# A change to a kernel

A Trainium2 kernel in raw Bass. Each change is traced through the code before it is run; then its result is given, and at the end why.

## The inputs

The reference program's inputs, by name, type and shape:

~~~text
x: float32 [32, 32, 512]
ctx_1024: float32 [32, 257, 512]
mask_1x1xSxS2_ik0: int32 [1, 1, 32, 257]
L0_xattn_Wq: float32 [512, 512]
L0_xattn_bq: float32 [512]
L0_xattn_Wk: float32 [512, 512]
L0_xattn_bk: float32 [512]
L0_xattn_Wv: float32 [512, 512]
L0_xattn_bv: float32 [512]
L0_xattn_Wo: float32 [512, 512]
L0_xattn_bo: float32 [512]
L0_attn_Wq: float32 [512, 512]
L0_attn_bq: float32 [512]
L0_attn_Wk: float32 [512, 512]
L0_attn_bk: float32 [512]
L0_attn_Wv: float32 [512, 512]
L0_attn_bv: float32 [512]
L0_ffn_W1: float32 [8, 512, 2048]
L0_ffn_W2: float32 [8, 2048, 512]
L0_ffn_Wg: float32 [512, 8]
L0_ffn_bg: float32 [8]
~~~

## The kernel

This version passes the check below. Parts that the changes do not touch are left out, as marked.

~~~python
from contextlib import ExitStack
from itertools import count
import concourse.bass as bass
from concourse import mybir
F32 = mybir.dt.float32
F16 = mybir.dt.float16
I32 = mybir.dt.int32
U32 = mybir.dt.uint32
ALU = mybir.AluOpType
ACT = mybir.ActivationFunctionType
AX_X = mybir.AxisListType.X
P = 128
B, S, D = 32, 32, 512
# ... lines 14 to 16 left out
KC = D // P
HC = P // DK
T = B * S
NT = T // P
# ... lines 21 to 28 left out
P_BLOCKS = 2 * KC * LM // P + 1
E, FF = 8, 2048
# ... lines 31 to 37 stand in the diff
EPS = 1e-5
SX = 2.0 ** 8
# ... lines 40 to 44 left out
S2 = 2.0 ** 7
SH = 2.0 ** 3
NEG = -1e30
ISD = 1.0 / (float(DK) ** 0.5)
def perceiver_block(nc, i, out):
    ctx = ExitStack()
    with ctx:
# ... lines 52 to 55 left out
        banks = [ctx.enter_context(nc.psum_tensor(f"bank{n}", [P, 512], F32)) for n in range(8)]
        BA, BB, BC, BD, BE, BF, BG, BH = banks
# ... lines 58 to 64 left out
        H_BANKS = (BA, BB, BE, BF)
# ... lines 66 to 71 left out
        def view(off, shape, dt, parts=P):
# ... lines 73 to 85 left out
            def take(self, shape, dt, parts=P):
                v = view(self.at, shape, dt, parts)
                self.at += -(-size(shape, dt) // 32) * 32
                assert self.at <= self.end, (self.at, self.end)
                return v
        keep = Region(0, 28 * KB)
# ... lines 92 to 113 left out
        perm = keep.take([NT, CAP], F16)
        slot_iota = keep.take([CAP], F32)
# ... lines 116 to 118 left out
        wg_hl = [keep.take([KC, E], F16) for _ in range(2)]
        bg_bc = keep.take([E], F32)
        rank_order = keep.take([E], F32)
        tok_ids = keep.take([NT, 2], F16)
        own_ids = keep.take([NT, E, 2], F16)
        own_rank = keep.take([NT], F32)
        id_offset = keep.take([2], F32)
        logits, is_max, score, slot_of = (keep.take([NT, E], F32) for _ in range(4))
# ... lines 127 to 132 stand in the diff
        quarter_offset = keep.take([2], F32)
        ab_stage = keep.take([2, 2, 4], F32)
        ab_sd = keep.take([2, 2, 4], F32)
        ab = [keep.take([2, 2, 4], F16) for _ in range(2)]
        xa = Region(28 * KB, 204 * KB)
        q_off = xa.at
        qT = [xa.take([KC, T], F16) for _ in range(2)]
        wk_off = xa.at
        wk = [xa.take([KC, D], F16) for _ in range(2)]
        wv = [xa.take([KC, D], F16) for _ in range(2)]
        wo_off = xa.at
        wo = [xa.take([KC, D], F16) for _ in range(2)]
        attT = [xa.take([KC, T], F16) for _ in range(2)]
# ... lines 146 to 197 left out
        dft = [fa.take([2, 2, NF], F16) for _ in range(2)]
        idft = fa.take([KC, NF], F32)
        wf_off = fa.at
        wf = [[fa.take([KC, D], F16) for _ in range(2)] for _ in range(3)]
        assert fa.at <= kT_off
        spec_off = fa.at
        spec = [[fa.take([KC, D], F32) for _ in range(2)] for _ in range(3)]
        after_spec = fa.at
        prod = view(dft_off, [2, D], F32)
        PW = KC * 512
        PIECE = 8 * KB
# ... lines 209 to 214 stand in the diff
            return k % 4 if is_first(n) else k
        def piece_landed(n, k):
            if is_first(n):
# ... lines 218 to 229 left out
        hid_hl = [ea.take([FC, CAP], F16) for _ in range(2)]
        hid_f = [ea.take([2, CAP], F32) for _ in range(4)]
        xs = ea.take([2, KC, CAP], F16)
        x_rows = [ea.take([2 * D], F16), ea.take([2 * D], F16, parts=CB)]
        y_rows = [ea.take([D], F32), ea.take([P], F32)]
        x2_rows = [ea.take([D], F32), ea.take([P], F32)]
# ... lines 236 to 242 left out
        products unbound irfft_ps x2_done chain_dve chain_pool pool_waits
# ... lines 244 to 263 left out
        def _(sp):
# ... lines 265 to 310 left out
            for m in range(STEPS):
# ... lines 312 to 314 left out
                if m == 1:
                    sp.wait_ge(s["q_lo"], 2 * KC)
                    load_mixing(1)
                    load_mixing(2)
# ... lines 319 to 325 stand in the diff
                    sp.wait_ge(s["w_lo"], 2 + n)
                    sp.wait_ge(s["wt_lo"], 6)
# ... lines 328 to 354 left out
            for k in range(PIECES):
                if k < 4:
                    sp.wait_ge(s["e_lo"], k + 5)
                if k == 4:
# ... lines 359 to 371 stand in the diff
                        expert_pieces(r * E + e, e)
        @block.gpsimd
        def _(pool):
            g = nc.gpsimd
            def power(n):
                ts = slice(LN_GROUPS[n][0], LN_GROUPS[n][-1] + 1)
# ... lines 378 to 395 left out
            def last_keys(m, b):
# ... lines 397 to 399 left out
                g.tensor_tensor(p_last_f[:, js], sm[:, js, LM], recip[:, js], ALU.mult).then_inc(s["last_f32"], 1)
# ... lines 401 to 482 left out
            def l2_lo(t):
                pool.wait_ge(s["l2_hi"], t + 1)
                g.tensor_tensor(l2_tile(1, t), l2_f[:, t, :], l2_tile(0, t), ALU.subtract).then_inc(s["l2_lo"], 1)
# ... lines 486 to 493 left out
            power(6)
            out_rows = (out.rearrange("b q d -> (b q) d"), out.rearrange("b q (j d) -> (b q j) d", d=P))
# ... lines 496 to 511 stand in the diff
            def expert(n, e):
# ... lines 513 to 524 stand in the diff
            def round_(r, first=False):
# ... lines 526 to 532 stand in the diff
            pool.wait_ge(s["l2_stored"], 64)
            round_(0, True)
# ... lines 535 to 545 stand in the diff
            def hi(dst, src, scale):
                return a.activation(dst, src, ACT.Copy, scale=scale)
            def weight_hi(dst, src, landed):
                act.wait_ge(s[landed], 16)
                hi(dst[0], src, SW).then_inc(s["w_hi"], 1)
            def tokens_hi(dst, base, half):
                for t in range(half * HT, (half + 1) * HT):
                    act.wait_ge(s["tr_ps"], base + t + 1)
                    hi(dst(0, t), TR_BANKS[t % 4][:].rearrange("p (c x) -> p c x", c=KC), SX
# ... lines 555 to 559 left out
            def v_first(t):
                act.wait_ge(s["proj_ps"], KC + t + 1)
                hi(v_hl[0][:, t, :], FIRST_PROJ[KC + t][:], 1.0 / SW).then_inc(s["proj_hi"], 1)
# ... lines 563 to 574 left out
            def p_hi(m, b):
                act.wait_ge(s["recip_done"], m * 2 + 1 + b)
                for j in range(b * KC, b * KC + KC):
                    hi(p_hl[0][b][:, j - b * KC, :], sm[:, j, 0:LM], recip[:, j:j + 1]).then_inc(s["p_hi"], 1)
            def first_step():
                for k in range(KC):
                    act.wait_ge(s[f"first_landed{k}"], 32)
                    hi(wk[0][:, k], wk_stage[:, k], SW).then_inc(s["first_hi"], 1)
                    hi(ctx_hl[0][0][:, k], ctx_stage[0][:, k], SX).then_inc(s["first_hi" if k < KC - 1 else "split_hi"], 1)
# ... lines 584 to 591 left out
                hi(ctxl[0], ctxl_stage, SX).then_inc(s["ctxl_split"], 1)
# ... lines 593 to 596 left out
                hi(ctx_hl[1][0], ctx_stage[1], SX).then_inc(s["split_hi"], 1)
# ... lines 598 to 600 left out
                hi(ab[0], ab_sd, SW).then_inc(s["ab_split"], 1)
# ... lines 602 to 606 left out
                hi(vlast[0], BC[:, 0:P], 1.0 / SW).then_inc(s["last_hi"], 1)
# ... lines 608 to 612 left out
                for rows in (B, 2 * B):
                    hi(vl_cur[rows:rows + 1].rearrange("p (b c) x -> p b c x", b=PB),
                       bv_stage[rows:rows + 1].unsqueeze(1).broadcast_to((1, PB, KC, P)), SX).then_inc(s["bv_hi"], 1)
# ... lines 616 to 624 left out
            def mixing_weights_hi(k, n):
# ... lines 626 to 628 left out
                hi(wt[k][n][0], (wt_a[k], wt_sum)[n], SW).then_inc(s["wt_hi"], 1)
# ... lines 630 to 633 left out
            def fold_hi(n):
                act.wait_ge(s["fold_ps"], n + 1)
                hi(wf[n // KC][0][:, n % KC, :], FOLD_BANKS[n % 4][:], SF / (SW * SW)).then_inc(s["fold_hi"], 1)
            def step(st, par, landed, cur=True, nxt=True, mixing=None):
# ... lines 638 to 646 left out
                def v_hi(t):
                    if cur:
                        act.wait_ge(s["proj_ps"], n0 + 5 + t)
                        hi(v_hl[0][:, t, :], proj_bank(KC + t)[:], 1.0 / SW).then_inc(s["proj_hi"], 1)
                    else:
                        fold_hi(8 + t)
                def attention_hi():
                    act.wait_ge(s["pv_ps"], st * 2)
                    hi(att_st[0], pv_rows, 1.0 / SP_).then_inc(s["pv_hi"], 1)
# ... lines 656 to 661 left out
                if nxt:
                    act.wait_ge(s[f"ctx_landed{1 - par}"], landed)
                    hi(ctx_hl[1 - par][0], ctx_stage[1 - par], SX).then_inc(s["split_hi"], 1)
# ... lines 665 to 668 left out
                if st - 2 in OUT_STEPS:
                    n = OUT_STEPS.index(st - 2)
                    act.wait_ge(s[f"wo_landed{n}"], 16)
                    hi(wo[0][:, 2 * n:2 * n + 2], wo_stage, SW).then_inc(s["w_hi"], 1)
# ... lines 673 to 693 left out
            hi(dft_bias, BG[:, 0:KC * 4].rearrange("p (c m) -> p c m", c=KC), 1.0 / (SW * SW)).then_inc(s["abias_done"], 1)
            def piece_hi(n, k):
                at = piece_stage(n, k)
                act.wait_ge(s[f"e_landed{at}"], piece_landed(n, k))
                hi(w_hl[k][0], e_stage[at], SG if k < 4 else S2).then_inc(s["e_hi"], 1)
            tokens_hi(ln1T_tile, NT, 0)
            act.wait_ge(s["abias_done"], 1)
            def l2_split(t):
# ... lines 702 to 705 left out
                hi(l2_tile(0, t), l2_f[:, t, :], 1.0).then_inc(s["l2_hi"], 1)
            def gate_transpose_out(t):
                act.wait_ge(s["lt_ps"], t + 1)
                a.activation(l2T[:, t].rearrange("p h c x -> p (h c x)"), (BG, BH)[t % 2][:].bitcast(F16), ACT.Copy
                             ).then_inc(s["lt_done"], 1)
            for n, (m, c, half) in enumerate(SPEC_ORDER):
# ... lines 712 to 714 left out
                a.activation(spec[m][half][:, c, :], (BC, BD)[n % 2][:], ACT.Identity,
                             bias=dft_bias[:, c, m:m + 1], scale=1.0 / (SX * SF)).then_inc(s["spec_done"], 1)
# ... lines 717 to 723 stand in the diff
                        l2_split(t)
            act.wait_ge(s["unbound"], 2)
# ... lines 726 to 737 left out
            gate_transpose_out(HT + 2)
            gate_transpose_out(HT + 3)
# ... lines 740 to 752 stand in the diff
                        piece_hi(n, PIECES - 2)
                    elif k == 2:
                        piece_hi(n, PIECES - 1)
                    elif nxt and k % 2 and k > 1:
                        piece_hi(n + 1, k // 2 - 1)
                if nxt:
                    piece_hi(n + 1, 3)
                    act.wait_ge(s["y_ps"], n * 2 + 1)
                    piece_hi(n + 1, 4)
# ... lines 762 to 769 stand in the diff
            with act.If(act.value_load(more_rounds[0:1, 0:1], min_val=0, max_val=1) > 0):
                with act.Fori(1, ROUNDS) as r:
                    act.wait_ge(s["y_ps"], r * (2 * E))
# ... lines 773 to 776 left out
        def _(dve):
            v = nc.vector
            chain = count(1)
            def lo(dst, src, scale, h):
                return v.scalar_tensor_tensor(dst, src, scale, h, ALU.mult, ALU.subtract)
            def variances(ts, scale=1.0):
                for t in ts:
                    last = v.bn_aggr(mean_var[:, t, :], stats[:, t, :])
                last.then_inc(s["chain_dve"], 1)
                dve.wait_ge(s["chain_dve"], next(chain))
                v.tensor_scalar(var_eps[:, ts[0]:ts[-1] + 1], mean_var[:, ts[0]:ts[-1] + 1, 1], EPS, scale, ALU.add,
                                ALU.mult).then_inc(s["ln_var"], 1)
            def normalise(n, dst):
                dve.wait_ge(s["ln_rstd"], n + 1)
                for t in LN_GROUPS[n]:
                    v.tensor_scalar(dst[:, t, :], x_tok[:, t, :], mean_var[:, t, 0:1], rstd[:, t:t + 1],
                                    ALU.subtract, ALU.mult).then_inc(s["ln_out"], 1)
# ... lines 794 to 801 left out
            def token_stats(half):
# ... lines 803 to 805 left out
                last.then_inc(s["chain_dve"], 1)
                dve.wait_ge(s["chain_dve"], next(chain))
# ... lines 808 to 815 left out
            def query_lo(n):
# ... lines 817 to 819 left out
                v.tensor_tensor(qT[1][:, c, cols], q_f[n % 2], qT[0][:, c, cols], ALU.subtract).then_inc(s["q_lo"], 1)
            def scores(st, j):
                bank = SCORE_BANKS[j % 4]
                dve.wait_ge(s["s_ps"], st * PAIRS + j + 1)
                v.scalar_tensor_tensor(sm[:, j, :], bank[:, 0:L], bank[:, L:L + 1], mask_bias,
                                       ALU.add, ALU.add).then_inc(s["s_free"], 1)
            def maxima(st, b):
                js = slice(b * KC, b * KC + KC)
                dve.wait_ge(s["s_free"], st * PAIRS + 4 + 4 * b)
                v.reduce_max(row_max[:, js], sm[:, js, :], AX_X).then_inc(s["s_max"], 1)
# ... lines 830 to 845 left out
            def first_step():
# ... lines 847 to 860 left out
                v.tensor_scalar(bq_scaled, bq_col, SX, None, ALU.mult).then_inc(s["bq_done"], 1)
                k_bias = [kT[n][:, :, :, L] for n in range(2)]
                bk_all = bk_col.unsqueeze(2).broadcast_to((P, KC, PB))
                v.tensor_scalar(k_bias[0], bk_all, SK, None, ALU.mult).then_inc(s["chain_dve"], 1)
                dve.wait_ge(s["chain_dve"], next(chain))
# ... lines 866 to 879 left out
                v.tensor_tensor(ab_sd[:, 1], ab_stage[:, 0], ab_stage[:, 1], ALU.subtract).then_inc(s["ab_split"], 1)
# ... lines 881 to 891 left out
                lo(vlast[1], BC[:, 0:P], 1.0 / SW, vlast[0]).then_inc(s["last_lo"], 1)
# ... lines 893 to 905 left out
                lo(own, bv_stage[rows].unsqueeze(1).broadcast_to((1, PB, KC, P)), SX, own).then_inc(s["bv_lo"], 1)
# ... lines 907 to 917 left out
            def add_bias(n):
                dve.wait_ge(s["bias_landed"], 16)
                v.tensor_tensor(x_tok[:, n], x_tok[:, n], bias_tile, ALU.add).then_inc(s["x_biased"], 1)
            def weight_sums(k):
                dve.wait_ge(s[f"wt_landed{k}"], 16)
                v.tensor_tensor(wt_sum, wt_a[k], wt_b[k], ALU.add).then_inc(s["wt_sums"], 1)
                dve.wait_ge(s["wt_sums"], 2 * k + 1)
                v.tensor_tensor(wt_b[k], wt_a[k], wt_b[k], ALU.subtract).then_inc(s["wt_sums"], 1)
            def weight_half_sums(k):
                dve.wait_ge(s["wt_sums"], 2 * k + 2)
                for n, (dst, z) in enumerate(((wt_a[k], wt_sum), (wt_sum, wt_b[k]))):
# ... lines 929 to 931 left out
                    v.tensor_tensor(dst[:, 1], z[:, 0], z[:, 1], ALU.subtract).then_inc(s["wt_halves"], 1)
# ... lines 933 to 1007 left out
            def x1(t):
                dve.wait_ge(s["wo_ps"], t + 1)
                v.scalar_tensor_tensor(x_tok[:, t, :], (BE, BF, BA, BB)[t % 4][:], 1.0 / (SX * SW), x_tok[:, t, :],
                                       ALU.mult, ALU.add).then_inc(s["x1_done"], 1)
# ... lines 1012 to 1016 left out
            last.then_inc(s["chain_dve"], 1)
            dve.wait_ge(s["chain_dve"], next(chain))
# ... lines 1019 to 1025 left out
            last.then_inc(s["chain_dve"], 1)
            dve.wait_ge(s["chain_dve"], next(chain))
            variances(LN_GROUPS[3])
            normalise(3, xhat1)
            def piece_lo(n, k):
                dve.wait_ge(s["e_hi"], n * 8 + k + 1)
                lo(w_hl[k][1], e_stage[piece_stage(n, k)], SG if k < 4 else S2, w_hl[k][0]).then_inc(s["e_lo"], 1)
            rr, ii, ri, ir = (bind_sums[:, n] for n in range(4))
            a1, a2, b2 = (lhs_bind[:, n] for n in range(3))
            def bind(half, parity):
# ... lines 1036 to 1040 left out
                v.tensor_tensor(prod, k_, v_, ALU.mult).then_inc(s["products"], 1)
                dve.wait_ge(s["products"], done + 1)
                v.reduce_sum(bind_sums[:, 0:2, parity, bs], by_batch, AX_X).then_inc(s["products"], 1)
                dve.wait_ge(s["products"], done + 2)
                v.tensor_tensor(prod[:, 0], k_[:, 0], v_[:, 1], ALU.mult)
                v.tensor_tensor(prod[:, 1], k_[:, 1], v_[:, 0], ALU.mult).then_inc(s["products"], 1)
                dve.wait_ge(s["products"], done + 3)
                v.reduce_sum(bind_sums[:, 2:4, parity, bs], by_batch, AX_X).then_inc(s["products"], 1)
# ... lines 1049 to 1053 left out
                if parity == 0:
                    last.then_inc(s["chain_dve"], 1)
                    dve.wait_ge(s["chain_dve"], next(chain))
# ... lines 1057 to 1060 left out
                last.then_inc(s["chain_dve"], 1)
                dve.wait_ge(s["chain_dve"], next(chain))
            def unbind(half, parity):
# ... lines 1064 to 1066 left out
                def part(m, r):
# ... lines 1068 to 1079 left out
            def x2(t):
# ... lines 1081 to 1084 left out
                v.tensor_tensor(both, both, even.unsqueeze(1).broadcast_to((P, 2, NF)), ALU.add
                                ).then_inc(s["chain_dve"], 1)
                dve.wait_ge(s["chain_dve"], next(chain))
                v.tensor_tensor(both[:, 0], both[:, 0], odd, ALU.add)
                v.tensor_tensor(both[:, 1], both[:, 1], odd, ALU.subtract).then_inc(s["x2_done"], 1)
                dve.wait_ge(s["x2_done"], t + 1)
                return v.bn_stats(stats[:, t, :], x_tok[:, t, :])
            def l2_lo(t):
                dve.wait_ge(s["l2_hi"], t + 1)
                v.tensor_tensor(l2_tile(1, t), l2_f[:, t, :], l2_tile(0, t), ALU.subtract).then_inc(s["l2_lo"], 1)
# ... lines 1095 to 1105 left out
            last.then_inc(s["chain_dve"], 1)
            dve.wait_ge(s["chain_dve"], next(chain))
# ... lines 1108 to 1114 left out
            for n, (t, u) in ((5, LN_GROUPS[5]), (6, LN_GROUPS[6])):
                x2(t)
                x2(u).then_inc(s["chain_dve"], 1)
                dve.wait_ge(s["chain_dve"], next(chain))
                variances((t, u), SX ** -2)
                if n == 5:
                    dve.wait_ge(s["ln_rstd"], n + 1)
                    v.scalar_tensor_tensor(shift[:, t:u + 1], mean_var[:, t:u + 1, 0], -1.0, rstd[:, t:u + 1],
                                           ALU.mult, ALU.mult).then_inc(s["l2_shift"], 1)
# ... lines 1124 to 1128 left out
            def by_tile(z):
                return z.unsqueeze(1).broadcast_to((P, NT, E))
            def by_expert(z):
                return z.unsqueeze(2).broadcast_to((P, NT, E))
            dve.wait_ge(s["logits_ps"], 1)
            v.scalar_tensor_tensor(
                logits, BC[:, 0:NT * E].rearrange("p (t e) -> p t e", e=E), 1.0 / (SX * SG), by_tile(bg_bc),
                ALU.mult, ALU.add).then_inc(s["chain_dve"], 1)
            dve.wait_ge(s["chain_dve"], next(chain))
            v.reduce_max(top, logits, AX_X).then_inc(s["chain_dve"], 1)
            dve.wait_ge(s["chain_dve"], next(chain))
            v.tensor_tensor(is_max, logits, by_expert(top), ALU.is_equal).then_inc(s["chain_dve"], 1)
            dve.wait_ge(s["chain_dve"], next(chain))
            v.tensor_tensor(score, is_max, by_tile(rank_order), ALU.mult).then_inc(s["chain_dve"], 1)
            dve.wait_ge(s["chain_dve"], next(chain))
            v.reduce_max(top2, score, AX_X).then_inc(s["chain_dve"], 1)
# ... lines 1145 to 1152 stand in the diff
            dve.wait_ge(s["chain_dve"], next(chain))
            v.reduce_max(own_rank, slot_of, AX_X).then_inc(s["chain_dve"], 1)
            dve.wait_ge(s["chain_dve"], next(chain))
            def slots(rank):
                for half in range(2):
                    ts = slice(half * HT, (half + 1) * HT)
                    v.tensor_tensor(perm[:, ts], slot_iota.unsqueeze(1).broadcast_to((P, HT, CAP)),
                                    rank[:, ts].unsqueeze(2).broadcast_to((P, HT, CAP)), ALU.is_equal
                                    ).then_inc(s["perm_done"], 1)
            def first_gathered(c):
                dve.wait_ge(s["first_ps"], c + 1)
                last = v.tensor_copy(xs[:, :, c, :], FIRST_BANKS[c][:, 0:2 * CAP].rearrange("p (z x) -> p z x", z=2))
# ... lines 1165 to 1174 stand in the diff
                                id_offset.unsqueeze(1).broadcast_to((P, E, 2)), ALU.add)
                v.tensor_tensor(ids[1], BH[0:CB, 2 * E:4 * E].rearrange("p (e n) -> p e n", n=2),
                                id_offset[0:CB].unsqueeze(1).broadcast_to((CB, E, 2)), ALU.add)
                v.scalar_tensor_tensor(quarter_ids, BH[:, 2 * E:4 * E].rearrange("p (e n) -> p e n", n=2), float(KC),
# ... lines 1179 to 1200 stand in the diff
                    elif k == 2:
                        piece_lo(n, PIECES - 1)
                    elif nxt and k == 3:
                        piece_lo(n + 1, 0)
                if nxt:
                    for k in range(1, 4):
                        piece_lo(n + 1, k)
                if nxt:
                    gathered(n + 1)
                    for k in range(4, PIECES - 2):
                        piece_lo(n + 1, k)
            def round_(r, first):
# ... lines 1213 to 1225 stand in the diff
                    take_ids(r)
                    for k in range(PIECES - 2):
# ... lines 1228 to 1243 stand in the diff
        def _(pe):
            m = nc.tensor
            def product(out_ap, pairs):
                pairs = list(pairs)
                for n, (w, x) in enumerate(pairs):
                    last = m.matmul(out_ap, w, x, start=(n == 0), stop=(n == len(pairs) - 1))
                return last
            def split_product(out_ap, w, x, wi, xi):
                return product(out_ap, [(u[wi(c)], z[xi(c)]) for c in range(KC) for u, z in hl_passes(w, x)])
# ... lines 1253 to 1259 left out
            def queries(ns):
                for n in ns:
                    half, c = divmod(n, KC)
                    pe.wait_ge(s["q_f32"], from_zero(n - 1))
                    split_product(Q_BANKS[n][:], wq, lnT,
                                  lambda k: (slice(None), k, slice(c * P, (c + 1) * P)),
                                  lambda k: (slice(None), k, slice(half * D, (half + 1) * D))).then_inc(s["q_ps"], 1)
# ... lines 1267 to 1435 left out
            def bias_spectra():
                pe.wait_ge(s["ab_split"], 3)
                pe.wait_ge(s["pv_free"], STEPS * PB)
                for c in range(KC):
                    parity, part = divmod(c, 2)
# ... lines 1441 to 1444 left out
            for t in range(NT):
# ... lines 1446 to 1450 left out
                split_product((BE, BF, BA, BB)[t % 4][:], attT, wo,
                              lambda k: (slice(None), k, slice(t * P, (t + 1) * P)),
                              lambda k: (slice(None), k, slice(None))).then_inc(s["wo_ps"], 1)
# ... lines 1454 to 1459 left out
            def spectra(ns):
                for n in ns:
                    mm, c, half = SPEC_ORDER[n]
                    pe.wait_ge(s["spec_done"], from_zero(n - 1))
                    split_product((BC, BD)[n % 2][:], wf[mm], ln1T[half],
                                  lambda k: (slice(None), k, slice(c * P, (c + 1) * P)),
                                  lambda k: (slice(None), k, slice(None))).then_inc(s["spec_ps"], 1)
# ... lines 1467 to 1526 left out
            product(BE[:, 0:E], [(ones16, onehot16[:, k, :]) for k in range(NT)]).then_inc(s["count_ps"], 1)
# ... lines 1528 to 1540 left out
            def slot_ids(r):
                pe.wait_ge(s["own_done"], 1)
                pe.wait_ge(s["perm_done"], 2 * r + 4)
                product(BH[:, 0:2 * E], [(perm[:, t, 0:P], own_ids[:, t].rearrange("p e n -> p (e n)"))
                                         for t in range(NT)])
                for j in range(KC):
                    last = product(BH[j * CB:(j + 1) * CB, 2 * E:4 * E],
# ... lines 1548 to 1555 stand in the diff
                            last = m.transpose(bank[:, c * CAP + lo_:c * CAP + hi_],
                                               x_rows[part][:, z * D + c * P:z * D + (c + 1) * P],
                                               ident16[0:hi_ - lo_, 0:hi_ - lo_])
                last.then_inc(s["xt_ps"], 1)
            def last_slots(cs):
                for c in cs:
                    w = [z.rearrange("p (f d) -> p f d", f=KC) for z in w_hl[4 + c]]
                    for g in range(KC):
                        f = c * KC + g
                        for u, z in ((0, 0), (1, 0), (0, 1)):
                            for j in range(KC):
                                last = m.matmul(BD[j * CB:(j + 1) * CB, 0:P], hid_hl[z][:, f, P:CAP],
                                                w[u][:, g, j * P:(j + 1) * P],
# ... lines 1569 to 1574 stand in the diff
                    pe.wait_ge(s["gelu_done"], from_zero(n * 8 + k - 3))
# ... lines 1576 to 1586 stand in the diff
                    pe.wait_ge(s["e_lo"], n * 8 + 5 + c)
                    w = [z.rearrange("p (f d) -> p f d", f=KC) for z in w_hl[4 + c]]
                    for g in range(KC):
                        f = c * KC + g
                        if f % 2 == 0:
                            pe.wait_ge(s["h_lo"], n * 8 + f // 2 + 1)
# ... lines 1593 to 1602 stand in the diff
                if first:
                    first_gather()
# ... lines 1605 to 1607 left out
                expert(r * E, first=first)
                if first:
                    for e in range(1, E - 1):
                        expert(e)
                else:
                    with pe.Fori(1, E - 1) as e:
                        expert(r * E + e)
# ... lines 1615 to 1630 left out
def host_constants():
# ... lines 1632 to 1642 left out
    hi = fs.astype(np.float16)
# ... lines 1644 to 1656 left out
    return {
# ... lines 1658 to 1660 left out
        "idft": chunks(inv[:, :NF].astype(np.float32)),
        "ident": np.eye(P, dtype=np.float32),
        "ident16": np.eye(P, dtype=np.float16),
        "own_head": np.tile(np.repeat(np.eye(2, dtype=np.float32), DK, 0), (2, 1)),
        "slot_iota": np.tile(np.arange(1, CAP + 1, dtype=np.float32), (P, 1)),
        "tri16": np.triu(np.ones((P, P), np.float16), 1),
        "ones16": np.ones((P, P), np.float16),
# ... lines 1668 to 1673 stand in the diff
def lay_out(x, ctx_1024, mask_1x1xSxS2_ik0, L0_xattn_Wq, L0_xattn_bq, L0_xattn_Wk, L0_xattn_bk, L0_xattn_Wv,
            L0_xattn_bv, L0_xattn_Wo, L0_xattn_bo, L0_attn_Wq, L0_attn_bq, L0_attn_Wk, L0_attn_bk, L0_attn_Wv,
# ... lines 1676 to 1688 left out
    last = c[:, LM].reshape(B, KC, P).transpose(2, 1, 0)
# ... lines 1690 to 1718 left out
~~~

## The check

Each version is built for the chip and then run in the instruction-level simulator with its race detector on. The run must end, and the outputs must be finite and agree with the reference within bounds. A version can fail by a data race, a semaphore race, a deadlock, NaN or inf, wrong values, a read of memory that it has not written, or a refusal by the build. The simulator fills memory that was never written with NaN and refuses most reads of bytes that still belong to an earlier tile.

## Change 1, to the kernel above

~~~diff
--- before.py
+++ after.py
@@ -31,7 +31,11 @@
 FC = FF // P
 CAP = 160
 CB = CAP - P
-ROUNDS = -(-T // CAP)
+CAPS = (160, 160, 160, 160, 136, 112, 136, 120)
+RANK_AT = (0, 1, 2, 3, 4, 7, 5, 6)
+PARTS = [2 if cap > P else 1 for cap in CAPS]
+LEAN = PARTS.count(1)
+ROUNDS = 1 - (min(CAPS) - T) // CAP
 PIECES = 8
 NF = D // 2
 HT = NT // 2
@@ -127,6 +131,14 @@
         onehot16 = keep.take([NT, E], F16)
         top, top2 = (keep.take([NT], F32) for _ in range(2))
         most = keep.take([1], F32)
+        order_key = keep.take([E], F32)
+        by_expert_consts = keep.take([4, E], F32)
+        key_offset, rank_at, expert_no, cap_of = (by_expert_consts[:, n] for n in range(4))
+        counts, expert_rank, sorted_counts, order_f = (keep.take([E], F32) for _ in range(4))
+        order = keep.take([E], I32)
+        pair_table = keep.take([2, E, E], F32)
+        token_rank = keep.take([NT], F32)
+        at_position = keep.take([NT, E], F32)
         more_rounds = keep.take([1], I32)
         ids = [keep.take([E, 2], I32), keep.take([E, 2], I32, parts=CB)]
         quarter_ids = keep.take([E, 2], I32)
@@ -209,6 +221,14 @@
         e_stage = ([view((172 + 8 * n) * KB, [PW], F32) for n in range(4)]
                    + [view(q_off + n * PIECE, [PW], F32) for n in range(4)])
         assert q_off + 4 * PIECE <= wo_off
+        def caps_of(n):
+            return CAPS[n] if isinstance(n, int) else CAP
+        def parts_of(n):
+            return PARTS[n] if isinstance(n, int) else 2
+        def rows_before(n):
+            return 16 * sum(PARTS[:n]) if isinstance(n, int) else n * 32 - 16 * LEAN
+        def fat_before(n):
+            return sum(z == 2 for z in PARTS[:n]) if isinstance(n, int) else n - LEAN
         def is_first(n):
             return isinstance(n, int) and n == 0
         def piece_stage(n, k):
@@ -319,7 +339,8 @@
                     for src, dst in ((i["slot_iota"], slot_iota), (i["tri16"], tri16), (i["ones16"], ones16),
                                      (i["wg"], wg_stage), (i["bg"].partition_broadcast(P), bg_bc),
                                      (i["rank_order"], rank_order), (i["tok_ids"], tok_ids),
-                                     (i["id_offset"], id_offset), (i["quarter_offset"], quarter_offset)):
+                                     (i["id_offset"], id_offset), (i["quarter_offset"], quarter_offset),
+                                     (i["by_expert"], by_expert_consts)):
                         sp.dma_start(dst, src).then_inc(s["gate_landed"], 16)
                 if m in OUT_STEPS:
                     n = OUT_STEPS.index(m)
@@ -359,13 +380,14 @@
                     sp.wait_ge(s["l2_stored"], 64)
                     sp.wait_ge(s["xs_done"], 2)
                 load_piece(1, 1, k)
-            def expert_pieces(n, e):
+            def expert_pieces(n, at):
+                e = sp.value_load(order[0:1, bass.ds(at, 1)], min_val=0, max_val=E - 1)
                 for k in range(PIECES):
                     sp.wait_ge(s["e_lo"], n * PIECES + (k - 7))
                     load_piece(n, e, k)
+            sp.wait_ge(s["routed"], 1)
             with sp.Fori(2, E) as e:
                 expert_pieces(e, e)
-            sp.wait_ge(s["routed"], 1)
             with sp.If(sp.value_load(more_rounds[0:1, 0:1], min_val=0, max_val=1) > 0):
                 with sp.Fori(1, ROUNDS) as r:
                     with sp.Fori(0, E) as e:
@@ -496,16 +518,19 @@
             x2_dram_rows = (i["x2_dram"], i["x2_dram"].rearrange("t (j d) -> (t j) d", d=P))
             row_ids, row_counts = (ids[0], quarter_ids), (T, T * KC)
             def scatter(n, e):
-                for part in range(2):
-                    pool.wait_ge(s["y_out" if part else "y_head"], n + 1)
+                for part in range(parts_of(n)):
+                    if part == 0 and parts_of(n) == 2:
+                        pool.wait_ge(s["y_head"], fat_before(n) + 1)
+                    else:
+                        pool.wait_ge(s["y_out"], n + 1)
                     pool.sem_inc(s["pool_waits"], 1)
                     g.indirect_dma_start(out=out_rows[part], out_offset=bass.IndirectOffsetOnAxis(
                                              ap=row_ids[part][:, e, 1:2].bitcast(U32), axis=0),
                                          in_=y_rows[part], in_offset=None, bounds_check=row_counts[part] - 1,
                                          oob_is_err=False
                                          ).then_inc(s["scattered"], 16)
-            def gather_tokens(e):
-                for part in range(2):
+            def gather_tokens(n, e):
+                for part in range(parts_of(n)):
                     g.indirect_dma_start(out=x_rows[part], out_offset=None, in_=i["l2_dram"],
                                          in_offset=bass.IndirectOffsetOnAxis(ap=ids[part][:, e, 0:1].bitcast(U32), axis=0)
                                          ).then_inc(s["x_rows_landed"], 16)
@@ -513,12 +538,12 @@
                 if e + 1 < E:
                     pool.wait_ge(s["xt_ps"], n)
                     pool.sem_inc(s["pool_waits"], 1)
-                    gather_tokens(e + 1)
+                    gather_tokens(n + 1, e + 1)
                 if e > 0:
                     scatter(n - 1, e - 1)
                 else:
                     pool.wait_ge(s["x2_stored"], 16)
-                for part in range(2):
+                for part in range(parts_of(n)):
                     g.indirect_dma_start(out=x2_rows[part], out_offset=None, in_=x2_dram_rows[part],
                                          in_offset=bass.IndirectOffsetOnAxis(ap=row_ids[part][:, e, 0:1].bitcast(U32), axis=0)
                                          ).then_inc(s["rows_landed"], 16)
@@ -526,7 +551,7 @@
                 pool.wait_ge(s["ids_done"], r + 1)
                 pool.sem_inc(s["pool_waits"], 1)
                 if not first:
-                    gather_tokens(0)
+                    gather_tokens(r * E, 0)
                 for e in range(E):
                     expert(r * E + e, e)
                 scatter(r * E + (E - 1), E - 1)
@@ -535,11 +560,11 @@
             pool.wait_ge(s["routed"], 1)
             with pool.If(pool.value_load(more_rounds[0:1, 0:1], min_val=0, max_val=1) > 0):
                 with pool.Fori(1, ROUNDS) as r:
-                    pool.wait_ge(s["scattered"], r * (32 * E))
+                    pool.wait_ge(s["scattered"], rows_before(r * E))
                     pool.sem_inc(s["pool_waits"], 1)
                     round_(r)
-                pool.wait_ge(s["scattered"], 32 * E * ROUNDS)
-            pool.wait_ge(s["scattered"], 32 * E)
+                pool.wait_ge(s["scattered"], 32 * E * ROUNDS - 16 * LEAN)
+            pool.wait_ge(s["scattered"], rows_before(E))
         @block.scalar
         def _(act):
             a = nc.scalar
@@ -717,7 +742,7 @@
                 if n in EARLY_PIECES:
                     piece_hi(0, EARLY_PIECES.index(n))
                 if n == 18:
-                    act.wait_ge(s["gate_landed"], 16 * 9)
+                    act.wait_ge(s["gate_landed"], 16 * 10)
                     hi(wg_hl[0], wg_stage, SG).then_inc(s["wg_split"], 1)
                 if n == 20:
                     for t in range(HT):
@@ -740,13 +765,15 @@
             for k in range(4, PIECES - 2):
                 piece_hi(0, k)
             def expert(n, prev=True, nxt=True):
+                slots = slice(0, caps_of(n))
                 for k in range(FC // 2):
                     act.wait_ge(s["h_ps"], n * 8 + k + 1)
                     act.wait_ge(s["h_lo"], from_zero(n * 8 + k - 3))
-                    a.activation(hid_f[k % 4], H_BANKS[k % 4][:, 0:2 * CAP].rearrange("p (c x) -> p c x", c=2),
+                    a.activation(hid_f[k % 4][:, :, slots],
+                                 H_BANKS[k % 4][:, 0:2 * CAP].rearrange("p (c x) -> p c x", c=2)[:, :, slots],
                                  ACT.Gelu_apprx_tanh, scale=1.0 / (SX * SG)).then_inc(s["gelu_done"], 1)
                     act.wait_ge(s["gelu_done"], n * 8 + k + 1)
-                    hi(hid_hl[0][:, 2 * k:2 * k + 2, :], hid_f[k % 4], SH).then_inc(s["h_hi"], 1)
+                    hi(hid_hl[0][:, 2 * k:2 * k + 2, slots], hid_f[k % 4][:, :, slots], SH).then_inc(s["h_hi"], 1)
                     if k == 0:
                         if prev:
                             act.wait_ge(s["y_ps"], n * 2)
@@ -762,8 +789,12 @@
                     piece_hi(n + 1, 5)
             def experts(r):
                 expert(r * E, prev=False)
-                with act.Fori(1, E - 1) as e:
-                    expert(r * E + e)
+                if is_first(r):
+                    for e in range(1, E - 1):
+                        expert(e)
+                else:
+                    with act.Fori(1, E - 1) as e:
+                        expert(r * E + e)
                 expert(r * E + (E - 1), nxt=False)
             experts(0)
             act.wait_ge(s["routed"], 1)
@@ -1145,8 +1176,6 @@
             dve.wait_ge(s["chain_dve"], next(chain))
             v.tensor_tensor(onehot16, score, by_expert(top2), ALU.is_equal).then_inc(s["onehot_done"], 1)
             dve.wait_ge(s["onehot_done"], 1)
-            v.tensor_tensor(own_ids, onehot16.unsqueeze(3).broadcast_to((P, NT, E, 2)),
-                            tok_ids.unsqueeze(2).broadcast_to((P, NT, E, 2)), ALU.mult).then_inc(s["own_done"], 1)
             dve.wait_ge(s["rank_ps"], 1)
             v.scalar_tensor_tensor(slot_of, BD[:, 0:NT * E].rearrange("p (t e) -> p t e", e=E), 1.0, onehot16,
                                    ALU.add, ALU.mult).then_inc(s["chain_dve"], 1)
@@ -1165,10 +1194,37 @@
                 if c % 2:
                     last.then_inc(s["xs_done"], 1)
             def gathered(n):
+                slots = slice(0, caps_of(n))
                 dve.wait_ge(s["xt_ps"], n)
                 for z in range(2):
-                    v.tensor_copy(xs[:, z].rearrange("p c x -> p (c x)"),
-                                  (BG, BH)[z][:].bitcast(F16)[:, 0:KC * CAP]).then_inc(s["xs_done"], 1)
+                    v.tensor_copy(xs[:, z, :, slots],
+                                  (BG, BH)[z][:].bitcast(F16)[:, 0:KC * CAP].rearrange("p (c x) -> p c x", c=KC)[:, :, slots]
+                                  ).then_inc(s["xs_done"], 1)
+            def over_pairs(z):
+                return z.unsqueeze(1).broadcast_to((P, E, E))
+            def along_pairs(z):
+                return z.unsqueeze(2).broadcast_to((P, E, E))
+            def chained(op):
+                op.then_inc(s["chain_dve"], 1)
+                dve.wait_ge(s["chain_dve"], next(chain))
+            def expert_order():
+                chained(v.scalar_tensor_tensor(order_key, counts, float(E), key_offset, ALU.mult, ALU.add))
+                chained(v.tensor_tensor(pair_table[:, 0], over_pairs(order_key), along_pairs(order_key), ALU.is_gt))
+                chained(v.reduce_sum(expert_rank, pair_table[:, 0], AX_X))
+                chained(v.tensor_tensor(score, onehot16, by_tile(expert_rank), ALU.mult))
+                chained(v.reduce_sum(token_rank, score, AX_X))
+                chained(v.tensor_tensor(at_position, by_tile(rank_at), by_expert(token_rank), ALU.is_equal))
+                v.tensor_tensor(own_ids, at_position.unsqueeze(3).broadcast_to((P, NT, E, 2)),
+                                tok_ids.unsqueeze(2).broadcast_to((P, NT, E, 2)), ALU.mult).then_inc(s["own_done"], 1)
+                chained(v.tensor_tensor(pair_table[:, 0], along_pairs(rank_at), over_pairs(expert_rank), ALU.is_equal))
+                v.tensor_tensor(pair_table[:, 1], pair_table[:, 0], over_pairs(expert_no), ALU.mult)
+                chained(v.tensor_tensor(pair_table[:, 0], pair_table[:, 0], over_pairs(counts), ALU.mult))
+                v.reduce_sum(order_f, pair_table[:, 1], AX_X)
+                chained(v.reduce_sum(sorted_counts, pair_table[:, 0], AX_X))
+                v.tensor_copy(order, order_f)
+                chained(v.tensor_tensor(sorted_counts, sorted_counts, cap_of, ALU.subtract))
+                chained(v.reduce_max(most, sorted_counts, AX_X))
+                v.tensor_scalar(more_rounds, most, 0.0, None, ALU.is_gt).then_inc(s["routed"], 1)
             def take_ids(r):
                 dve.wait_ge(s["ids_ps"], r + 1)
                 v.tensor_tensor(ids[0], BH[:, 0:2 * E].rearrange("p (e n) -> p e n", n=2),
@@ -1179,22 +1235,28 @@
                                        quarter_offset.unsqueeze(1).broadcast_to((P, E, 2)), ALU.mult, ALU.add
                                        ).then_inc(s["ids_done"], 1)
             def rows_out(n):
-                dve.wait_ge(s["rows_landed"], n * 32 + 32)
-                dve.wait_ge(s["y_main"], n + 1)
+                dve.wait_ge(s["rows_landed"], rows_before(n + 1))
+                if parts_of(n) == 1:
+                    dve.wait_ge(s["y_ps"], n * 2 + 2)
+                    v.scalar_tensor_tensor(y_rows[0], BC[:], 1.0 / (S2 * SH), x2_rows[0], ALU.mult, ALU.add
+                                           ).then_inc(s["y_out"], 1)
+                    return
+                dve.wait_ge(s["y_main"], fat_before(n) + 1)
                 v.scalar_tensor_tensor(y_rows[0], BC[:], 1.0 / (S2 * SH), x2_rows[0], ALU.mult, ALU.add
                                        ).then_inc(s["y_head"], 1)
                 dve.wait_ge(s["y_ps"], n * 2 + 2)
                 v.scalar_tensor_tensor(y_rows[1], BD[:, 0:P], 1.0 / (S2 * SH), x2_rows[1], ALU.mult, ALU.add
                                        ).then_inc(s["y_out"], 1)
             def expert(n, prev=True, nxt=True, first=False):
+                slots = slice(0, caps_of(n))
                 if prev:
                     rows_out(n - 1)
                 for k in range(FC // 2):
                     dve.wait_ge(s["h_hi"], n * 8 + k + 1)
-                    v.scalar_tensor_tensor(hid_hl[1][:, 2 * k:2 * k + 2, :], hid_f[k % 4], SH,
-                                           hid_hl[0][:, 2 * k:2 * k + 2, :], ALU.mult, ALU.subtract
+                    v.scalar_tensor_tensor(hid_hl[1][:, 2 * k:2 * k + 2, slots], hid_f[k % 4][:, :, slots], SH,
+                                           hid_hl[0][:, 2 * k:2 * k + 2, slots], ALU.mult, ALU.subtract
                                            ).then_inc(s["h_lo"], 1)
-                    if first and k == 2:
+                    if first and k == 3:
                         take_ids(0)
                     if k == 0:
                         piece_lo(n, PIECES - 2)
@@ -1213,13 +1275,13 @@
                 if first:
                     slots(slot_of[:, :, 0])
                     dve.wait_ge(s["count_ps"], 1)
-                    v.reduce_max(most, BE[:, 0:E], AX_X).then_inc(s["chain_dve"], 1)
+                    v.tensor_copy(counts, BE[:, 0:E]).then_inc(s["chain_dve"], 1)
                     dve.wait_ge(s["chain_dve"], next(chain))
-                    v.tensor_scalar(more_rounds, most, float(CAP), None, ALU.is_gt).then_inc(s["routed"], 1)
                     piece_lo(0, 4)
                     for c in range(KC):
                         first_gathered(c)
                     slots(own_rank)
+                    expert_order()
                     piece_lo(0, 5)
                 else:
                     slots(own_rank)
@@ -1228,16 +1290,23 @@
                         piece_lo(r * E, k)
                     gathered(r * E)
                 expert(r * E, prev=False, first=first)
-                with dve.Fori(1, E - 1) as e:
-                    expert(r * E + e)
+                if first:
+                    for e in range(1, E - 1):
+                        expert(e)
+                else:
+                    with dve.Fori(1, E - 1) as e:
+                        expert(r * E + e)
                 expert(r * E + (E - 1), nxt=False)
                 rows_out(r * E + (E - 1))
             round_(0, True)
             dve.wait_ge(s["routed"], 1)
             with dve.If(dve.value_load(more_rounds[0:1, 0:1], min_val=0, max_val=1) > 0):
+                chained(v.tensor_tensor(score, at_position, by_tile(cap_of), ALU.mult))
+                chained(v.reduce_sum(token_rank, score, AX_X))
+                chained(v.scalar_tensor_tensor(own_rank, own_rank, float(CAP), token_rank, ALU.add, ALU.subtract))
                 with dve.Fori(1, ROUNDS) as r:
                     v.tensor_scalar(own_rank, own_rank, -float(CAP), None, ALU.add).then_inc(s["ranks_moved"], 1)
-                    dve.wait_ge(s["scattered"], r * (32 * E))
+                    dve.wait_ge(s["scattered"], rows_before(r * E))
                     dve.wait_ge(s["ranks_moved"], r)
                     round_(r, False)
         @block.tensor
@@ -1548,8 +1617,8 @@
                                    [(perm[:, t, P:CAP], own_ids[:, t].rearrange("p e n -> p (e n)")) for t in range(NT)])
                 last.then_inc(s["ids_ps"], 1)
             def token_transposes(n):
-                pe.wait_ge(s["x_rows_landed"], n * 32)
-                for part, (lo_, hi_) in enumerate(((0, P), (P, CAP))):
+                pe.wait_ge(s["x_rows_landed"], rows_before(n + 1) - 16 * PARTS[0])
+                for part, (lo_, hi_) in enumerate(((0, P), (P, CAP))[:parts_of(n)]):
                     for z in range(2):
                         bank = (BG, BH)[z][:].bitcast(F16)
                         for c in range(KC):
@@ -1569,6 +1638,7 @@
                                                 start=(f == 0 and u + z == 0), stop=(f == FC - 1 and z == 1))
                 last.then_inc(s["y_ps"], 1)
             def expert(n, nxt=True, first=False):
+                cap, parts = caps_of(n), parts_of(n)
                 pe.wait_ge(s["xs_done"], n * 2 + 2)
                 for k in range(FC // 2):
                     pe.wait_ge(s["e_lo"], n * 8 + k // 2 + 1)
@@ -1576,11 +1646,11 @@
                     for f in range(2):
                         at = (2 * k + f) % 4 * P
                         w = [z.rearrange("p (c f) -> p c f", c=KC) for z in w_hl[k // 2]]
-                        last = product(H_BANKS[k % 4][:, f * CAP:(f + 1) * CAP],
-                                       [(w[u][:, c, at:at + P], xs[:, z, c, :]) for c in range(KC)
+                        last = product(H_BANKS[k % 4][:, f * CAP:f * CAP + cap],
+                                       [(w[u][:, c, at:at + P], xs[:, z, c, 0:cap]) for c in range(KC)
                                         for u, z in ((0, 0), (0, 1), (1, 0))])
                     last.then_inc(s["h_ps"], 1)
-                    if first and k == 1:
+                    if first and k == 2:
                         slot_ids(0)
                 pe.wait_ge(s["y_out"], n)
                 for c in range(KC):
@@ -1593,10 +1663,12 @@
                         for u, z in ((0, 0), (1, 0), (0, 1)):
                             last = m.matmul(BC[:], hid_hl[z][:, f, 0:P], w[u][:, g, :],
                                             start=(f == 0 and u + z == 0), stop=(f == FC - 1 and z == 1))
-                    if c == KC - 1:
+                    if c == KC - 1 and parts == 2:
                         last.then_inc(s["y_main"], 1)
-                    if c % 2:
+                    if c % 2 and parts == 2:
                         last_slots((c - 1, c))
+                    elif c % 2:
+                        last.then_inc(s["y_ps"], 1)
                     if nxt and c == (1 if first else 0):
                         token_transposes(n + 1)
             def round_(r, first=False):
@@ -1668,6 +1740,8 @@
         "rank_order": np.tile(np.arange(E, 0, -1, dtype=np.float32), (P, 1)),
         "tok_ids": np.stack([np.arange(T), np.arange(T) - 2 * T], 1).reshape(NT, P, 2).swapaxes(0, 1).astype(np.float16),
         "id_offset": np.tile(np.array([0, 2 * T], np.float32), (P, 1)),
+        "by_expert": np.tile(np.array([[E - e + (T * E * (2 - e) * 2 if e < 2 else 0) for e in range(E)],
+                                       RANK_AT, range(E), CAPS], np.float32), (P, 1, 1)),
         "quarter_offset": np.stack([np.arange(P) // CB, np.arange(P) // CB + 2 * T * KC], 1).astype(np.float32),
         "diag": np.tile(np.eye(PAIRS, dtype=np.float32), (LAST_ROWS // PAIRS, 1)),
     }
~~~

### Trace

1. Hunks in order.
- Constants: CAPS, RANK_AT, PARTS, LEAN, ROUNDS.
- `keep` tiles: order_key, by_expert_consts, counts, order, pair_table, token_rank, at_position and others.
- Helpers: caps_of, parts_of, rows_before, fat_before.
- A tenth gate DMA; SP reads `order` and waits `routed` earlier.
- Pool: scatter and gathers run over parts_of(n); `scattered` totals change.
- ACT: gate wait 160, slot slices, first round unrolled.
- DVE: own_ids moved, gathered sliced, expert_order new, rows_out split, take_ids at k 3, own_rank correction inside the If.
- PE: x_rows_landed waits, cap columns, slot_ids at k 2, y_main/y_ps split.
- Host table `by_expert`.

2. Constants. CAPS (160,160,160,160,136,112,136,120) give PARTS [2,2,2,2,2,1,2,1] and LEAN 2. ROUNDS = 1 - (112-1024)//160 = 1+6 = 7, enough for 112 + 6*160 = 1072 tokens, and equal to the old value. The new tiles take 32+128+128+32+512+32+256 = 1120 bytes. The total of `keep` depends on unseen lines, and its assert closes it only at build.

3. Gate DMA: `by_expert` is [4, E] tiled to (128,4,8), matching the tile. ACT waits `16 * 10` before wg_hl; wg_split leads to the PE logits and on to DVE through `logits_ps`, so DVE's read of key_offset follows all ten landings.

4. Does the order make sense? Key = 8*count + (8-e), plus 32768 for expert 0 and 16384 for expert 1; 8*count is at most 8192, so ranks 0 and 1 are forced, and all values are exact in fp32. `pair_table[a,b]` = key[b] > key[a], and the sum over b is the rank of a. There are no ties, because 8-e differs. Then order[pos] = sum over b of (rank_at[pos] == expert_rank[b]) * b. Position 0 is expert 0 and position 1 is expert 1, matching the static loads `load_piece(1, 1, k)` and `slots(slot_of[:, :, 0])`. Position 5 (cap 112) gets rank 7 and position 7 (cap 120) rank 6. own_ids are indexed by position through at_position, so ids and loaded weights agree.

5. Hazards inside expert_order. Does every read-after-write have a wait? order_key, the rank table, expert_rank, score, token_rank and at_position are each chained. `pair_table[:, 1]` and `order_f` carry no increment, but the next op on the same FIFO engine is chained and waited before their readers. `v.tensor_copy(order, order_f)` is followed by two chained ops before `routed`, so SP's read after `sp.wait_ge(s["routed"], 1)` follows the write. score's former reader, onehot16, is behind `onehot_done`. Operands are SBUF f32 or f16; own_ids values (0..1023 and -2048..-1025) are exact in f16.

6. Does the moved `routed` wait on SP deadlock? expert_order comes before DVE's expert(0) and needs count_ps, first_ps and pieces 0 to 4 of expert 0. SP's loads of expert 1 stand before the wait: k 3 needs e_lo 8, and k 4 needs `xs_done` 2, incremented before expert_order. Nothing before `routed` needs expert 2's pieces.

7. own_done later: slot_ids waits own_done 1 and perm_done 4, both issued by DVE before expert(0). PE issues slot_ids after h_ps 3. DVE runs take_ids after h_lo 4, which needs h_ps 4, which PE issues after slot_ids; no cycle. Another own_done wait in the omitted PE lines cannot be seen. BH is next written by token_transposes(1), which needs x_rows landed, hence ids_done. BE, read into counts, is reused as an H bank at k 2; PE has waited xs_done 2, later on DVE than that copy.

8. x_rows_landed by hand: the wait is rows_before(n+1) - 32. n=1: 64-32 = 32. n=5: 16*11-32 = 144, against landed 4*32+16 = 144. n=7: 224-32 = 192, against 12*16. Symbolic n=8: 9*32-32-32 = 224, against 192+32. The next gather waits `xt_ps` n, so only one expert's gather is in flight.

9. rows_landed: n=0: 32. n=5: 176. n=7: 224. n=8: 256, against 224+32. x2 gather n+1 is issued after scatter(n), which waits y_out n+1, so later rows cannot meet an earlier wait, and x2_rows has been read before reuse.
- y_head and y_main for fat n: n=4 waits 5, n=6 waits 6, n=8 waits 8-2+1 = 7. They rise once per fat expert, six in round 0.
- scattered: rows_before(8) = 224; the final total is 32*8*7-32. Both match 14 parts in round 0 and 16 afterwards.

10. Reuse of y_rows by DVE while a scatter reads it: the scatter of n-1 is issued on Pool before x2's gather of n, and rows_out(n) waits for that gather to land in full. The Trainium skill's DMA page says that within one engine's queue a later completion implies earlier reads finished. For n=5 only part 0 is gathered, but it spans 128 partitions and therefore 16 engines, so it covers both parts of scatter(4).

11. Lean PE path, n=5. At c=1 and c=3 `last.then_inc(s["y_ps"], 1)` gives 2n+1 and 2n+2, the same two increments as last_slots. At 2n+1 the matmuls for pieces 4 and 5 are complete in program order, so ACT's `piece_hi(n + 1, 4)` is safe. rows_out waits y_ps 2n+2 and reads all 128 rows of BC; the next BC write waits y_out n+1. `last` on a lean expert carries no y_main, so no increment is doubled.

12. Stale slots. `hid_hl[z][:, f, 0:P]` at n=5 reads slots 112..127, written by expert 4 (136 slots). At n=7, 120..127 come from expert 6. last_slots at n=4 reads 136..159 left by expert 3. All were written and are ordered by earlier semaphores. Unfilled slots have a second id of 2T, dropped by bounds_check. When a count exceeds its cap, a token may first be scattered with a stale row; then more_rounds is 1, own_rank becomes own_rank + 160 - cap, and after subtracting 160 slot cap+1 becomes slot 1 of round 1. Round 1 scatters after `scattered` reaches 224, so the right row overwrites.

13. Partial columns: H writes f*160..f*160+cap, and ACT reads those through `[:, :, slots]`. Lean transposes write 0..127 of each 160 and gathered reads 0..111 or 0..119. The two groups in an H bank are sequential, so the second start flag does not break a sum in progress. tensor_copy, activation and scalar_tensor_tensor shapes agree at [P,4,cap] and [P,2,cap].

14. Names: the local `slots` slice in DVE's expert and gathered shadows the function `slots`, but neither body calls it; round_ still sees the function. In the first round ACT, DVE and PE all pass plain ints, so the helpers take the table branch; inside Fori n is symbolic and takes the offset branch. piece_landed for int n above 1 is partly unseen, though n=1 was already an int before. chain numbers in the If follow the last unconditional one, and no printed chain wait comes after.

15. Weighing: counters, ordering and values all close on printed lines. What stays open is `keep`'s total and SP's dynamic read of `order[0:1, bass.ds(at, 1)]` as builder matters. The riskiest new access is that SP read of `order`, closed by `sp.wait_ge(s["routed"], 1)` after two chained ops. The forecast is a pass.

Verdict before the run: it passes the check (chance of passing: 83 in 100).

### Result

The version passed the check. It also gave the right result on a Trainium2 chip.

## Why change 1 passed

A near version failed with a data race:

~~~text
PsumBankConflict: PSUM bank conflict (core 0): PE WRITE(bank4) and the earlier DVE READ(bank4) both use PSUM bank 4, partitions 0-31, and nothing orders them: the earlier instruction is DVE instruction #832 and engine PE is only synchronized with DVE instructions through #829.
[cut]
~~~

From that version to this one:

~~~diff
--- before.py
+++ after.py
@@ -135,5 +135,5 @@
         by_expert_consts = keep.take([4, E], F32)
         key_offset, rank_at, expert_no, cap_of = (by_expert_consts[:, n] for n in range(4))
-        expert_rank, sorted_counts, order_f = (keep.take([E], F32) for _ in range(3))
+        counts, expert_rank, sorted_counts, order_f = (keep.take([E], F32) for _ in range(4))
         order = keep.take([E], I32)
         pair_table = keep.take([2, E, E], F32)
@@ -1209,6 +1209,4 @@
                 dve.wait_ge(s["chain_dve"], next(chain))
             def expert_order():
-                dve.wait_ge(s["count_ps"], 1)
-                counts = BE[:, 0:E]
                 chained(v.scalar_tensor_tensor(order_key, counts, float(E), key_offset, ALU.mult, ALU.add))
                 chained(v.tensor_tensor(pair_table[:, 0], over_pairs(order_key), along_pairs(order_key), ALU.is_gt))
@@ -1277,4 +1275,7 @@
                 if first:
                     slots(slot_of[:, :, 0])
+                    dve.wait_ge(s["count_ps"], 1)
+                    v.tensor_copy(counts, BE[:, 0:E]).then_inc(s["chain_dve"], 1)
+                    dve.wait_ge(s["chain_dve"], next(chain))
                     piece_lo(0, 4)
                     for c in range(KC):
~~~

The near version broke on PSUM bank BE, which is `banks[4]`, the bank4 of the message. DVE takes the expert counts from `BE[:, 0:E]`, while PE reuses BE as `H_BANKS[2]` when `expert(0)` reaches k = 2. Before those matmuls PE waits `xs_done` 2. `gelu_done` is no guard there, since `from_zero(n * 8 + k - 3)` has a negative argument at k = 2. `own_done` is none either, because `slot_ids(0)` comes after the matmuls.

This version runs `v.tensor_copy(counts, BE[:, 0:E])` with a chain wait before any `first_gathered(c)`. The copy has therefore completed before `xs_done` reaches 2, and `expert_order` then reads SBUF only.

The near version set `counts = BE[:, 0:E]` inside `expert_order`, after the increment that takes `xs_done` to 2, so the key operation and the later product read bank 4 with nothing holding PE back. The message names bank4, a PE write and DVE instruction #832, with PE synchronized only through #829. The message does not print the line of #832, but the repair moves only those reads off bank 4 and passes, so #832 is one of them.

The rule comes from the message and the PSUM page: accesses by two engines to one bank and quadrant must be ordered. On a chip that page reports `PSUM_COLLISION`; the near version on a chip is not run.

The trace in hindsight. The forecast was right. Step 7 decided it: "PE has waited xs_done 2, later on DVE than that copy" is the order that the near version lacked: PE waited there too, but the reads of BE came after that increment. Step 15 ranked the SP read of `order` as riskiest instead; that read also passed.

No count and no ordering proved false here. Step 5's "Operands are SBUF f32 or f16" leaves out `order` and `more_rounds`, which are written as I32. Recounted: 1120 bytes, 7 rounds, waits 144, 192 and 224 in step 8, 224 and 1760 for `scattered`.

Steps 2, 7 and 14 each leave something to left-out lines: the `keep` total, other `own_done` waits and `piece_landed`. Step 3's link from `wg_split` to the PE logits also stands in left-out lines, so step 15's "all close on printed lines" says too much. Step 10 takes it from the page that the indirect gather spreads over 16 engines. The build settles the `keep` total and the dynamic read of `order`; the pass shows no deadlock from unseen `own_done` waits.

To carry over. When a change adds later reads of a PSUM bank that PE will reuse, find the semaphore PE waits on before its next write and check that the last read completes before that increment. If the values are needed longer, check that they are copied to SBUF ahead of it.
